# Per-group split of the score-maximum items between one and two groups ahead in the attention schedule

A Trainium2 kernel in raw Bass, reviewed for correctness before it was run.

## The reference

~~~python
import numpy as np
import jax
import jax.numpy as jnp
def _softmax(x, axis=-1):
    return jax.nn.softmax(x, axis=axis)
def _gelu(x):
    return jax.nn.gelu(x, approximate=True)
def _silu(x):
    return jax.nn.silu(x)
def _sigmoid(x):
    return jax.nn.sigmoid(x)
def _layernorm(x, axis=-1, eps=1e-05):
    m = jnp.mean(x, axis=axis, keepdims=True)
    v = jnp.var(x, axis=axis, keepdims=True)
    return (x - m) / jnp.sqrt(v + eps)
def _scatter_add(tgt, idx, src, axis=0):
    return tgt.at[idx].add(src)
def _segment_sum(src, seg, n):
    return jax.ops.segment_sum(src, seg, n)
kernel_name = 'mk_sandwich_d1_jaxref_r8_531cce'
def setup_inputs(seed: int=0):
    np.random.seed(seed)
    _w = jnp.asarray
    def _L0_attn_setup():
        import jax, jax.numpy as jnp
        import numpy as np
        import math
        B, S, E = (2, 256, 128)
        H, DC, DR = (16, 32, 128)
        HD = E // H
        def _linear_params(key, din, dout):
            k1, k2 = jax.random.split(key)
            bound = 1.0 / math.sqrt(din)
            w = jax.random.uniform(k1, (din, dout), minval=-bound, maxval=bound, dtype=jnp.float32)
            b = jax.random.uniform(k2, (dout,), minval=-bound, maxval=bound, dtype=jnp.float32)
            return (w, b)
        def _gelu(x):
            return jax.nn.gelu(x, approximate=False)
        def _rope_cos_sin(seq_len, d_rope):
            inv_freq = 1.0 / 10000.0 ** (jnp.arange(0, d_rope, 2, dtype=jnp.float32) / d_rope)
            t = jnp.arange(seq_len, dtype=jnp.float32)
            freqs = t[:, None] * inv_freq[None, :]
            emb = jnp.concatenate([freqs, freqs], axis=-1)
            return (jnp.cos(emb), jnp.sin(emb))
        def _apply_rope(x, cos, sin):
            d = x.shape[-1]
            x1, x2 = (x[..., :d // 2], x[..., d // 2:])
            rot = jnp.concatenate([-x2, x1], axis=-1)
            return x * cos + rot * sin
        key = jax.random.key(seed)
        ks = jax.random.split(key, 10)
        x = jax.random.normal(ks[0], (B, S, E), dtype=jnp.float32)
        wq, bq = _linear_params(ks[1], E, DC)
        wqc, bqc = _linear_params(ks[2], DC, E - DR)
        wqr, bqr = _linear_params(ks[3], E, DR)
        wkv, bkv = _linear_params(ks[4], E, DC)
        wkr, bkr = _linear_params(ks[5], E, DR)
        wkc, bkc = _linear_params(ks[6], DC, E - DR)
        wv, bv = _linear_params(ks[7], DC, E)
        wo, bo = _linear_params(ks[8], E, E)
        return dict(x=x, wq=wq, bq=bq, wqc=wqc, bqc=bqc, wqr=wqr, bqr=bqr, wkv=wkv, bkv=bkv, wkr=wkr, bkr=bkr, wkc=wkc, bkc=bkc, wv=wv, bv=bv, wo=wo, bo=bo)
    _L0_attn_in = _L0_attn_setup()
    def _L0_ffn_setup():
        import jax, jax.numpy as jnp
        import numpy as np
        EPS = 1e-05
        LN_EPS = 1e-05
        NUM_EXPERTS = 8
        TOP_K = 2
        HIDDEN = 128
        INTER = 256
        def _swiglu(x, wg, wu, wd):
            return jax.nn.silu(x @ wg) * (x @ wu) @ wd
        key = jax.random.key(seed)
        ks = jax.random.split(key, 10)
        B, S, H, I, E = (8, 512, HIDDEN, INTER, NUM_EXPERTS)
        std_h = 1.0 / np.sqrt(H)
        std_i = 1.0 / np.sqrt(I)
        return {'x': jax.random.normal(ks[0], (B, S, H), dtype=jnp.float32), 'ln_scale': jnp.ones((H,), dtype=jnp.float32), 'ln_bias': jnp.zeros((H,), dtype=jnp.float32), 'gate_w': jax.random.normal(ks[1], (E, H), dtype=jnp.float32) * 0.01, 'Wg': jax.random.normal(ks[2], (E, H, I), dtype=jnp.float32) * std_h, 'Wu': jax.random.normal(ks[3], (E, H, I), dtype=jnp.float32) * std_h, 'Wd': jax.random.normal(ks[4], (E, I, H), dtype=jnp.float32) * std_i, 'sWg': jax.random.normal(ks[5], (H, I), dtype=jnp.float32) * std_h, 'sWu': jax.random.normal(ks[6], (H, I), dtype=jnp.float32) * std_h, 'sWd': jax.random.normal(ks[7], (I, H), dtype=jnp.float32) * std_i}
    _L0_ffn_in = _L0_ffn_setup()
    _d = {'L0_attn_x': _L0_attn_in['x'], 'L0_attn_wq': _L0_attn_in['wq'], 'L0_attn_bq': _L0_attn_in['bq'], 'L0_attn_wqc': _L0_attn_in['wqc'], 'L0_attn_bqc': _L0_attn_in['bqc'], 'L0_attn_wqr': _L0_attn_in['wqr'], 'L0_attn_bqr': _L0_attn_in['bqr'], 'L0_attn_wkv': _L0_attn_in['wkv'], 'L0_attn_bkv': _L0_attn_in['bkv'], 'L0_attn_wkr': _L0_attn_in['wkr'], 'L0_attn_bkr': _L0_attn_in['bkr'], 'L0_attn_wkc': _L0_attn_in['wkc'], 'L0_attn_bkc': _L0_attn_in['bkc'], 'L0_attn_wv': _L0_attn_in['wv'], 'L0_attn_bv': _L0_attn_in['bv'], 'L0_attn_wo': _L0_attn_in['wo'], 'L0_attn_bo': _L0_attn_in['bo'], 'L0_ffn_ln_scale': _L0_ffn_in['ln_scale'], 'L0_ffn_ln_bias': _L0_ffn_in['ln_bias'], 'L0_ffn_gate_w': _L0_ffn_in['gate_w'], 'L0_ffn_Wg': _L0_ffn_in['Wg'], 'L0_ffn_Wu': _L0_ffn_in['Wu'], 'L0_ffn_Wd': _L0_ffn_in['Wd'], 'L0_ffn_sWg': _L0_ffn_in['sWg'], 'L0_ffn_sWu': _L0_ffn_in['sWu'], 'L0_ffn_sWd': _L0_ffn_in['sWd']}
    _x0 = _d['L0_attn_x']
    _d['L0_attn_x'] = jax.random.normal(jax.random.fold_in(jax.random.key(seed), 1), (4, 1024, 128), dtype=_x0.dtype)
    del _x0
    return _d
def reference(L0_attn_x, L0_attn_wq, L0_attn_bq, L0_attn_wqc, L0_attn_bqc, L0_attn_wqr, L0_attn_bqr, L0_attn_wkv, L0_attn_bkv, L0_attn_wkr, L0_attn_bkr, L0_attn_wkc, L0_attn_bkc, L0_attn_wv, L0_attn_bv, L0_attn_wo, L0_attn_bo, L0_ffn_ln_scale, L0_ffn_ln_bias, L0_ffn_gate_w, L0_ffn_Wg, L0_ffn_Wu, L0_ffn_Wd, L0_ffn_sWg, L0_ffn_sWu, L0_ffn_sWd):
    def _L0_attn_ref(x, wq, bq, wqc, bqc, wqr, bqr, wkv, bkv, wkr, bkr, wkc, bkc, wv, bv, wo, bo):
        import jax, jax.numpy as jnp
        import numpy as np
        import math
        B, S, E = (2, 256, 128)
        H, DC, DR = (16, 32, 128)
        HD = E // H
        def _linear_params(key, din, dout):
            k1, k2 = jax.random.split(key)
            bound = 1.0 / math.sqrt(din)
            w = jax.random.uniform(k1, (din, dout), minval=-bound, maxval=bound, dtype=jnp.float32)
            b = jax.random.uniform(k2, (dout,), minval=-bound, maxval=bound, dtype=jnp.float32)
            return (w, b)
        def _gelu(x):
            return jax.nn.gelu(x, approximate=False)
        def _rope_cos_sin(seq_len, d_rope):
            inv_freq = 1.0 / 10000.0 ** (jnp.arange(0, d_rope, 2, dtype=jnp.float32) / d_rope)
            t = jnp.arange(seq_len, dtype=jnp.float32)
            freqs = t[:, None] * inv_freq[None, :]
            emb = jnp.concatenate([freqs, freqs], axis=-1)
            return (jnp.cos(emb), jnp.sin(emb))
        def _apply_rope(x, cos, sin):
            d = x.shape[-1]
            x1, x2 = (x[..., :d // 2], x[..., d // 2:])
            rot = jnp.concatenate([-x2, x1], axis=-1)
            return x * cos + rot * sin
        b, s, _ = x.shape
        cq = _gelu(x @ wq + bq)
        q_c = cq @ wqc + bqc
        q_r = x @ wqr + bqr
        ckv = _gelu(x @ wkv + bkv)
        k_r = x @ wkr + bkr
        k_c = ckv @ wkc + bkc
        v = (ckv @ wv + bv).reshape(b, s, H, HD).transpose(0, 2, 1, 3)
        cos, sin = _rope_cos_sin(s, DR)
        q_r = _apply_rope(q_r, cos, sin)
        k_r = _apply_rope(k_r, cos, sin)
        q = _gelu(jnp.concatenate([q_c, q_r], axis=-1)).reshape(b, s, H, HD).transpose(0, 2, 1, 3)
        k = _gelu(jnp.concatenate([k_c, k_r], axis=-1)).reshape(b, s, H, HD).transpose(0, 2, 1, 3)
        scale = 1.0 / math.sqrt(HD)
        scores = jnp.einsum('bhqd,bhkd->bhqk', q, k) * scale
        causal = jnp.triu(jnp.ones((s, s), dtype=bool), k=1)
        scores = jnp.where(causal[None, None], -jnp.inf, scores)
        attn = jax.nn.softmax(scores, axis=-1)
        out = jnp.einsum('bhqk,bhkd->bhqd', attn, v)
        out = out.transpose(0, 2, 1, 3).reshape(b, s, E)
        return out @ wo + bo
    def _L0_ffn_ref(x, ln_scale, ln_bias, gate_w, Wg, Wu, Wd, sWg, sWu, sWd):
        import jax, jax.numpy as jnp
        import numpy as np
        EPS = 1e-05
        LN_EPS = 1e-05
        NUM_EXPERTS = 8
        TOP_K = 2
        HIDDEN = 128
        INTER = 256
        def _swiglu(x, wg, wu, wd):
            return jax.nn.silu(x @ wg) * (x @ wu) @ wd
        B, S, H = x.shape
        xf = x.reshape(-1, H)
        mu = jnp.mean(xf, axis=-1, keepdims=True)
        var = jnp.var(xf, axis=-1, keepdims=True)
        xn = (xf - mu) * jax.lax.rsqrt(var + LN_EPS) * ln_scale + ln_bias
        logits = xn @ gate_w.T
        probs = jax.nn.softmax(logits, axis=-1)
        tk_probs, tk_idx = jax.lax.top_k(probs, TOP_K)
        tk_probs = tk_probs / (jnp.sum(tk_probs, axis=-1, keepdims=True) + EPS)
        onehot = tk_idx[..., None] == jnp.arange(NUM_EXPERTS)[None, None, :]
        w = jnp.sum(tk_probs[..., None] * onehot.astype(tk_probs.dtype), axis=1)
        out = _swiglu(xf, sWg, sWu, sWd)
        for e in range(NUM_EXPERTS):
            out = out + w[:, e:e + 1] * _swiglu(xf, Wg[e], Wu[e], Wd[e])
        return out.reshape(B, S, H)
    x = L0_attn_x
    x = x + _layernorm(_L0_attn_ref(_layernorm(x, axis=-1), L0_attn_wq, L0_attn_bq, L0_attn_wqc, L0_attn_bqc, L0_attn_wqr, L0_attn_bqr, L0_attn_wkv, L0_attn_bkv, L0_attn_wkr, L0_attn_bkr, L0_attn_wkc, L0_attn_bkc, L0_attn_wv, L0_attn_bv, L0_attn_wo, L0_attn_bo), axis=-1)
    x = x + _layernorm(_L0_ffn_ref(_layernorm(x, axis=-1), L0_ffn_ln_scale, L0_ffn_ln_bias, L0_ffn_gate_w, L0_ffn_Wg, L0_ffn_Wu, L0_ffn_Wd, L0_ffn_sWg, L0_ffn_sWu, L0_ffn_sWd), axis=-1)
    return x
_drawn_inputs = setup_inputs
def setup_inputs(seed=0):
    import zlib
    import numpy as np
    out = dict(_drawn_inputs(seed))
    spreads = {'L0_ffn_ln_scale': (1.0, 0.2), 'L0_ffn_ln_bias': (0.0, 0.1)}
    factors = {'L0_attn_bqr': 14.865, 'L0_attn_bkr': 19.197}
    for name, (base, spread) in spreads.items():
        noise = np.random.default_rng([zlib.crc32(name.encode()), seed]).standard_normal(out[name].shape)
        drawn = base * np.exp(spread * noise) if base else spread * noise
        out[name] = jnp.asarray(drawn.astype(out[name].dtype))
    for name, factor in factors.items():
        out[name] = (out[name] * factor).astype(out[name].dtype)
    return out
~~~

## The kernel before

This version passed the check below.

Parts that the change does not touch are left out, as marked.

~~~python
from contextlib import ExitStack
import numpy as np
import concourse.bass as bass
from concourse import mybir
F32 = mybir.dt.float32
F32R = mybir.dt.float32r
BF16 = mybir.dt.bfloat16
I32 = mybir.dt.int32
ALU = mybir.AluOpType
ACT = mybir.ActivationFunctionType
AX_X = mybir.AxisListType.X
P = 128
B, S, E = 4, 1024, 128
H, HD = 16, 8
DC = 32
NE, INTER = 8, 256
EPS = 1e-5
SCALE = HD ** -0.5
NEG = -3.0e38
CT = 512
NT = CT // P
CHUNKS = B * S // CT
PAIRS = CHUNKS // 2
GH = 4
NG = H // GH
G = B * NG
QT = S // P
VW = HD + 1
ROWS = 6 * HD
MROWS = ROWS + 3
KROWS = 64
PAIR_OF_ONES = float(np.array([0x3F803F80], np.uint32).view(np.float32)[0])
DMA = 16
TOKENS = B * S
PICKS = 2 * TOKENS
REGION = TOKENS + P
TILES = PICKS // P + NE
SPARE = NE * REGION
SLOTS = SPARE + NE * P
XW = P + 2
COL_W, COL_ID = P, P + 1
PAIR_T = 2 * NT
T_RANK, T_BASE, T_EDGE, T_UPTO, T_TILE, T_DUMP = 0, 64, 128, 160, 224, 296
TAB_N = 368
def exists(i, n):
    return not isinstance(i, int) or 0 <= i < n
def wait(eng, sem, value):
    if not isinstance(value, int) or value > 0:
        eng.wait_ge(sem, value)
def wait_apart(eng, sem, value, passed):
    wait(eng, sem, value)
    if not isinstance(value, int):
        eng.sem_inc(passed, 1)
def at_row(a, b):
    if isinstance(b, int):
        return a[b]
    dims = " ".join(f"d{i}" for i in range(1, len(a.shape)))
    return a[bass.ds(b, 1)].rearrange(f"d0 {dims} -> (d0 d1) {dims[3:]}")
def peeled(eng, n, body):
    body(0)
    with eng.Fori(1, n - 1) as i:
        body(i)
    body(n - 1)
STEPS = [
    (0, [(0, 0, 512, 0)]),
    (0, [(1, 128, 384, 0), (3, 384, 128, 384)]),
    (0, [(2, 256, 256, 0)]),
    (1, [(0, 512, 512, 0)]),
    (1, [(1, 512, 512, 0)]),
    (1, [(2, 512, 512, 0)]),
    (1, [(3, 512, 512, 0)]),
    (1, [(4, 512, 512, 0)]),
    (1, [(5, 640, 384, 0), (7, 896, 128, 384)]),
    (1, [(6, 768, 256, 0)]),
]
NS = len(STEPS)
HALF0 = 3
PTN = 4
LAG = 2
DIAGS = [[col for kt, q0, n, col in segs if q0 == kt * P] for _, segs in STEPS]
DIAG_UNTIL = [sum(len(d) for d in DIAGS[:s + 1]) for s in range(NS)]
NDIAG = DIAG_UNTIL[-1]
TOP_AT, FULL_AT, BLOCKS = 8, 12, 40
QUADS = [[(0, 0, 1), (1, 1, 1), (2, 2, 1), (3, 3, 1)], [(7, 7, 1), (6, 6, 1), (5, 5, 1), (4, 4, 1)],
         [(4, 0, 4)], [(5, 0, 4)], [(6, 0, 4)], [(7, 0, 4)],
         [(1, 0, 1), (7, 4, 3)], [(2, 0, 2), (6, 4, 2)], [(3, 0, 3), (5, 4, 1)]]
QUAD_AT = [0, TOP_AT, FULL_AT, FULL_AT + 4, FULL_AT + 8, FULL_AT + 12, 28, 32, 36]
DIAGONAL = 2
MAX_ITEMS = [(f, quad) for f in range(GH // 2) for quad in range(len(QUADS))]
NM = len(MAX_ITEMS)
EARLY = 6
IN_ONE = 13
JOIN = 5
def wide_items(g):
    if g == -1:
        seq = [("max", 1, i) for i in range(NM)]
        return [seq + [("neg", 1, 0)]]
    nxt = [("max", 1, i) for i in range(0 if g == 0 else EARLY, NM)] if g + 1 < G else []
    neg = [("neg", 1, 0)] if g + 1 < G else []
    early = [("max", 2, i) for i in range(EARLY)] if g + 2 < G else []
    prev = [("out", -1, 1)] if g > 0 else []
    if g == 0:
        seq = nxt[:16] + [("out", 0, 0)] + nxt[16:] + early[:3] + neg + early[3:]
    else:
        seq = nxt[:8] + prev + nxt[8:] + early[:2] + [("out", 0, 0)] + early[2:3] + neg + early[3:]
    slots, at = [[] for _ in range(GH * NS)], 0
    for i, item in enumerate(seq):
        at = max(at, i * (GH * NS - 1) // max(N_ITEMS, len(seq)))
        if item[0] == "out":
            at = max(at, GH * (LAG + 2 + (0 if item[2] else HALF0 - 1)))
        slots[at].append(item)
    return slots
N_ITEMS = NM + 1 + 2
FIRST_T = 40
FIRST_P = FIRST_T // 2
NP = TILES // 2
LATE_T = TILES - FIRST_T
SIDE = {"base": (0, 24), "turn": (0, 32), "project": (1, 0), "xf": (2, 36), "logits0": (3, 0), "logits1": (3, 2), "ranks": (3, 28), "count": (3, 30)}
LAST_SIDE = {"ranks": (3, 13), "count": (3, 15)}
ROUTED = {9: (0,), 10: (1,), 12: (2,), 14: (3, 4), 16: (5,), 17: (6,), 19: (7,), 20: (8,), 21: (9,), 23: (10, 11), 24: (12,), 25: (13, 14), 26: (15,), 27: (16,)}
BANK_PAIRS = 2
SENT = {(0, 3): (4, 2), (0, 4): (6, 2), (0, 5): (8, 2), (0, 6): (10, 1), (1, 3): (11, 2), (1, 4): (13, 1), (1, 5): (14, 2)}
def side_pair(g):
    return g // NG - 1
def side_items(g, slot):
    q = side_pair(g)
    places = {**SIDE, **LAST_SIDE} if q == PAIRS - 2 else SIDE
    return [(kind, q) for kind, at in places.items()
            if q >= 0 and at == (g % NG, slot) and (kind != "base" or q == 0) and (kind != "count" or q == PAIRS - 2)]
def units():
    seq = []
    for c in range(CHUNKS):
        if c >= 4:
            seq += [("tile", 2 * (c - 4) + i, 0) for i in range(2)]
        seq += [("half", c, i) for i in range(2)]
    return seq + [("tile", q, 0) for q in range(8, NP)]
UNITS = units()
LEFT_P = NP - 8
OUT_FIRST = 4
PE_SUMS = 3
ROWS_FIRST = 6
def out_parts():
    first = UNITS.index(("tile", LEFT_P + 2, 0))
    plan = [[("sum", 0)], [("stats", 0)], [("shift", 0), ("sum", 1)], [("stats", 1)], [("shift", 1), ("sum", 2), ("row", 0)],
            [("stats", 2)]]
    return {first + i: parts for i, parts in enumerate(plan)}
OUT_PARTS = out_parts()
NORM_AT = {UNITS.index(("tile", LEFT_P + 2, 0)) + at: c for c, at in enumerate((3, 5))}
LAST_TILE = UNITS.index(("tile", NP - 1, 0))
BEFORE_TILES = UNITS.index(("tile", 0, 0)) - 1
def wide_order():
    order, n = [], 0
    for g in range(-1, G):
        for slot, items in enumerate(wide_items(g)):
            for kind, off, which in items:
                order.append((g, slot, kind, g + off, which, n))
                n += 1
            for kind, q in side_items(g, slot):
                order.append((g, slot, kind, q, 0, None))
    order.append((G, 0, "out", G - 1, 1, n))
    return order
WIDE = wide_order()
def used_after(kind, g, which):
    return next(n + 1 for _, _, k, gg, w, n in WIDE if (k, gg, w) == (kind, g, which))
def block_kernel(nc, x_d, wq_d, wqs_d, bq_d, wk_d, wks_d, bk_d, wkv_d, bkv_d, wv_d, bv_d, wo_d, bo_d,
                 const_d, lns_d, lnb_d, gate_d, wg_d, wu_d, wd_d, swg_d, swu_d, swd_d, cos_d, sin_d, tab_d, out_d):
    qd = nc.dram_tensor("q_parts", (B, H, 3, HD, S), BF16, kind="Internal").ap()
    kd = nc.dram_tensor("k_parts", (B, H, 3, HD, S), BF16, kind="Internal").ap()
    vd = nc.dram_tensor("v_ones", (B, P, QT, H * VW), F32, kind="Internal").ap()
    xs_d = nc.dram_tensor("sorted_rows", (SLOTS, XW), F32, kind="Internal").ap()
    xm_d = nc.dram_tensor("x_mid", (CHUNKS, P, NT, E), F32, kind="Internal").ap()
    xf_d = nc.dram_tensor("xf_turned", (CHUNKS, P, CT), F32, kind="Internal").ap()
    y_d = nc.dram_tensor("expert_rows", (PICKS + TILES * P, P), F32, kind="Internal").ap()
    x_v = x_d.rearrange("b (h t p) e -> b h p t e", h=2, p=P)
    out_v = out_d.rearrange("b (h t p) e -> b h p t e", h=2, p=P)
    with ExitStack() as top:
        ps = top.enter_context(nc.psum_tensor("ps", [P, 8, CT], F32))
        psw = ps[:, :, :].rearrange("p b n -> p (b n)")
        def sb(stack, name, shape, dt=F32):
            return stack.enter_context(nc.sbuf_tensor(name, shape, dt))
        def sem(stack, name):
            return stack.enter_context(nc.semaphore(name))
        w_gu = sb(top, "w_gu", [P, NE + 1, 2 * INTER])
        w_hi = sb(top, "w_hi", [P, NE + 1, 2 * INTER], F32R)
        w_lo = sb(top, "w_lo", [P, NE + 1, 2 * INTER], F32R)
        wo = sb(top, "wo", [P, E])
        bo_all = sb(top, "bo_all", [P, E])
        gate = sb(top, "gate", [P, NE])
        cols = sb(top, "cols", [P, 6])
        tab = sb(top, "tab", [P, TAB_N])
        identf = sb(top, "identf", [P, P])
        identb = sb(top, "identb", [P, P], BF16)
        neghalf = sb(top, "neghalf", [P, NT])
        RING = 3
        x1 = sb(top, "x_in", [P, 2, NT, E])
        q_space = sb(top, "q_space", [P, RING, GH, S], BF16)
        qr = q_space[:, :, 0:GH // 2]
        k_space = sb(top, "k_space", [P, RING, GH, S], BF16)
        kr = k_space[:, :, 0:GH // 2]
        vr = sb(top, "vr", [P, RING, QT, GH * VW])
        later = sb(top, "later", [P, 4, P], BF16)
        bm = sb(top, "block_max", [P, 2, GH, BLOCKS])
        wide_ready = sem(top, "wide_ready")
        wide_used = sem(top, "wide_used")
        IN_DMAS = 15
        Q_RUNS = [(0, 0, 3), (3, 0, 1), (4, 0, 2)]
        K_RUNS = [(0, 0, 2), (2, 0, 3), (5, 0, 1)]
        group_in = [sem(top, f"group_in{r}") for r in range(RING)]
        rows_in = sem(top, "rows_in")
        mask_ok = sem(top, "mask_ok")
        late_in = sem(top, "late_in")
        ident_ok = sem(top, "ident_ok")
        passed_dve = sem(top, "passed_dve")
        LATE = 10
        def load_group(sp, g):
            b, hg, r = g // NG, g % NG, g % RING
            for e in range(2):
                for dst, src, runs in ((qr, qd, Q_RUNS), (kr, kd, K_RUNS)):
                    for row, part, n in runs:
                        lo = KROWS * e + HD * row
                        sp.dma_start(dst[lo:lo + HD * n, r],
                                     src[b, hg * GH + e:(hg + 1) * GH:2, part:part + n].rearrange("h s d t -> (s d) h t")
                                     ).then_inc(group_in[r], DMA)
            sp.dma_start(vr[:, r], vd[b][:, :, hg * GH * VW:(hg + 1) * GH * VW]).then_inc(group_in[r], DMA)
            for e in range(2):
                fill_rows(sp, qr, r, KROWS * e + ROWS, KROWS * e + MROWS, 0).then_inc(group_in[r], DMA)
        def fill_rows(sp, a, r, lo, hi, value):
            return sp.dma_start(a[lo:hi, r].rearrange("p h s -> p (h s)").bitcast(F32),
                                const_d[value, 0:GH * S // 4].partition_broadcast(hi - lo))
        def head_rows(a, g, hh, cols):
            lo = KROWS * (hh % 2)
            return a[lo:lo + KROWS, g % RING, hh // 2, cols]
        def scores_for_max(pe, odd, g, which):
            f, quad = MAX_ITEMS[which]
            at = 0
            for qi, block, n in QUADS[quad]:
                for e in range(2):
                    last = nc.tensor.matmul(ps[:, 2 * odd + e, P * at:P * (at + n)],
                                            head_rows(qr, g, 2 * f + e, slice(qi * P, (qi + 1) * P)),
                                            head_rows(kr, g, 2 * f + e, slice(block * P, (block + n) * P)),
                                            start=at == 0, stop=quad >= DIAGONAL and at + n == 4, skip_group_check=True)
                at += n
            if quad < DIAGONAL:
                for e in range(2):
                    last = nc.tensor.matmul(ps[:, 2 * odd + e], identb[:], later[:].rearrange("p n k -> p (n k)"),
                                            start=False, stop=True, skip_group_check=True)
            last.then_inc(wide_ready, 1)
        def maxima(dve, odd, g, which):
            f, quad = MAX_ITEMS[which]
            at = QUAD_AT[quad]
            nc.vector.reduce_max(bm[:, g % 2, 2 * f:2 * f + 2, at:at + 4],
                                 ps[:, 2 * odd:2 * odd + 2].rearrange("p h (n k) -> p h n k", k=P), AX_X).then_inc(wide_used, 1)
        def ln_stats(dve, steps, base, src, st, mv, ve):
            for t in range(NT):
                last = nc.vector.bn_stats(st[:, t, :], src[:, t, :])
            last.then_inc(steps, 1)
            wait_apart(dve, steps, base + 1, passed_dve)
            for t in range(NT):
                last = nc.vector.bn_aggr(mv[:, t, :], st[:, t, :])
            last.then_inc(steps, 1)
            dve.wait_ge(steps, base + 2)
            nc.vector.tensor_scalar_add(ve, mv[:, :, 1], EPS).then_inc(steps, 1)
        with ExitStack() as one:
            w_q = sb(one, "w_q", [P, E])
            w_qs = sb(one, "w_qs", [P, E])
            w_k = sb(one, "w_k", [P, E])
            w_ks = sb(one, "w_ks", [P, E])
            w_kv = sb(one, "w_kv", [P, DC])
            b_kv = sb(one, "b_kv", [DC, 1])
            w_v = sb(one, "w_v", [DC + 1, E])
            cos = sb(one, "cos", [P, S])
            sin = sb(one, "sin", [P, S])
            st1 = sb(one, "st1", [P, 2, NT, 6])
            mv1 = sb(one, "mv1", [P, 2, NT, 2])
            ve1 = sb(one, "ve1", [P, 2, NT])
            rstd1 = sb(one, "rstd1", [P, 2, NT])
            xnT = sb(one, "xnT1", [P, 2, CT])
            ckvT = sb(one, "ckvT", [DC + 1, 2, CT])
            direct = sb(one, "direct", [P, 2, 2, CT])
            turned = sb(one, "turned", [P, 2, CT])
            full = sb(one, "full", [P, 2, 2, CT])
            rest = sb(one, "rest", [P, 2, 2, CT])
            parts = sb(one, "parts", [P, 2, 2, 3, CT], BF16)
            v_st = sb(one, "v_st", [P, 2, NT, H * VW])
            w_in = sem(one, "w_in")
            tables_in = sem(one, "tables_in")
            x_ok = [sem(one, f"x_in{p}") for p in range(2)]
            ones_ok = sem(one, "ones_ok")
            one_row = sem(one, "one_row")
            ln = sem(one, "ln")
            xn_ok = sem(one, "xn_ok")
            rstd_ok = sem(one, "rstd_ok")
            xT_ready = sem(one, "xT_ready")
            xT_ok = sem(one, "xT_ok")
            proj = sem(one, "proj")
            ckv_ok = sem(one, "ckv_ok")
            rope = sem(one, "rope")
            added = sem(one, "added")
            gelu_ok = sem(one, "gelu_ok")
            rest_ok = sem(one, "rest_ok")
# ... lines 301 to 305 left out
            NSTORE = 7
            W_DMAS = 10
            B_XT, B_C, B_V = 0, 5, 6
# ... lines 309 to 522 left out
        def xs(q):
            return xs_last if q == PAIRS - 1 else xs_early
        st = sb(top, "stats", [P, 2, 2, NT, 6])
        mv = sb(top, "mean_var", [P, 2, CHUNKS, NT, 2])
# ... lines 527 to 550 left out
        AT_DMAS = 1
        def at_rows(c):
            return (at_even, at_odd)[c // 2 % 2][:, c % 2]
        def att_ready(c):
            return used_after("out", NG * (c // 2 + 1) - 1, c % 2)
        set_up = sem(top, "set_up")
        built = sem(top, "built")
# ... lines 558 to 584 left out
        RT = R1 + R2 + R3
        WEIGHT_OPS = 2
# ... lines 587 to 716 left out
        def scaled(dve, c, bank):
            i = slice(c % 2 * NT, (c % 2 + 1) * NT)
            dve.wait_ge(logits_ok, c + 1 if c < CHUNKS - 2 else CHUNKS)
            dve.wait_ge(row_root, c // 2 + 1)
            v.tensor_tensor(lg[:, i], ps[:, bank, c % 2 * NT * NE:(c % 2 + 1) * NT * NE].rearrange("p (t e) -> p t e", e=NE),
# ... lines 722 to 851 left out
        with ExitStack() as two:
# ... lines 853 to 871 left out
            B_S, S_RING, B_O = 4, 3, 7
            NEG_DMAS = GH
            TILE_RING = 9
            BATCH = 8
# ... lines 876 to 959 left out
            B_XT, B_ONE, B_Y, B_HT = 0, 1, 6, 7
            B_ROWS, B_PROJ = (B_Y, B_HT), (B_ONE, B_XT)
            MORE_AT = 2 * PAIR_T * NE
            LAST = PAIRS - 1
            A, Z = CHUNKS - 2, CHUNKS - 1
# ... lines 965 to 979 left out
            def gated_by(eng, u):
                kind, n, i = UNITS[u]
                if kind == "tile":
                    eng.wait_ge(h_ok, n + 1)
                else:
                    eng.wait_ge(sh_hu, 2 * n + i + 1)
            def read_by(eng, u):
                kind, n, _ = UNITS[u]
                if kind == "tile":
                    eng.wait_ge(h_turned, n + 1)
                else:
                    eng.wait_ge(sh_down, n + 1)
            def kept_before(eng, u):
# ... lines 993 to 1000 left out
            def summed_rows(c):
                return ps[:, sum_bank(c)].rearrange("p (t e) -> p t e", e=E) if c >= PE_SUMS else shared[:, c]
            def tile_before(u):
                return u > 0 and UNITS[u - 1][0] == "tile" and u - 1 != LAST_TILE
            @block.sync
            def _(sp):
# ... lines 1007 to 1022 left out
                def side(g, slot):
                    q, r = side_pair(g), g % NG
                    if q < 0:
                        return
# ... lines 1027 to 1066 left out
                PADS_AT, HALF = 13, LATE_T // 2
# ... lines 1068 to 1123 left out
            def _(pool):
# ... lines 1125 to 1140 left out
                def side(g, s):
                    q, r = side_pair(g), g % NG
                    if q >= 0 and r == 1 and s == 4:
                        root(pool, 0, 2 * q)
# ... lines 1145 to 1150 left out
                    if q >= 0 and r == 2 and s == 6:
                        row_scale(pool, q)
                    start = 4 if g == G - 1 else 8
                    if q >= 0 and r == 3 and s == start - 1:
                        weights(pool, nc.gpsimd, q)
# ... lines 1156 to 1204 left out
            def _(act):
# ... lines 1206 to 1210 left out
                def rows_of(c):
                    return xf_in[:, c] if c < A else xfT[:, c % 2]
                def x_high(c):
                    if c < A:
                        act.wait_ge(xf_back[c > 1], DMA * (2, CHUNKS - 4)[c > 1])
                    else:
                        act.wait_ge(xfT_ok, c + 1)
                    wait(act, sh_up, 2 * (c - 1))
                    act.activation(x_hi[:, c % 2], rows_of(c), ACT.Copy).then_inc(x_hi_ok, 1)
                def side(g, slot):
                    q, r = side_pair(g), g % NG
                    if q < 0:
                        return
# ... lines 1224 to 1228 left out
                    for i in range(2):
# ... lines 1230 to 1232 left out
                        if r == 2 and 0 <= t < NT:
                            norm_rows(act, c, [t])
                    if (r, slot) == (3, 4 if q == LAST - 1 else 9):
                        exps(act, q)
                    if (g, slot) == (G - 1, 36):
# ... lines 1238 to 1304 left out
                for u, (kind, n, i) in enumerate(UNITS):
                    if kind == "tile":
# ... lines 1307 to 1309 left out
                        if n + 2 < NP:
                            keep_hi(n + 2)
                    else:
                        silu(u, n, i)
                        if i == 0 and n + 1 < CHUNKS:
# ... lines 1315 to 1332 left out
            def _(dve):
                v.memset(ps[:, B_O, :], 0.0).then_inc(zeroed, 1)
                def join(g, n):
# ... lines 1336 to 1341 left out
                    to = slots(1, (TOP_AT - 1, 2), (1, 3))
                    v.tensor_tensor(to, to, slots(28, (3, 2), (4, 3)), ALU.max).then_inc(joined, 1)
                    dve.wait_ge(joined, base + 2)
                    to = slots(2, (TOP_AT - 2, 2), (1, 2))
                    v.tensor_tensor(to, to, slots(33, (-3, 2), (4, 2)), ALU.max).then_inc(joined, 1)
                    dve.wait_ge(joined, base + 3)
                    to = slots(3, (TOP_AT - 3, 2))
                    v.tensor_tensor(to, to, slots(38, (-9, 2)), ALU.max).then_inc(joined, 1)
                    dve.wait_ge(joined, base + 4)
                    v.tensor_tensor(slots(4, (1, 4)), slots(TOP_AT + 3, (-1, 4)), fours[:], ALU.max).then_inc(joined, 1)
                def first_tiles(bank):
                    by_e = [1, FIRST_T, NE]
# ... lines 1354 to 1391 left out
                def item(p, kind, g, which, n):
# ... lines 1393 to 1403 left out
                    elif kind == "count":
                        first_tiles(bank_of(p))
                    elif kind == "max":
                        dve.wait_ge(wide_ready, n + 1)
                        if which == 0:
                            wait(dve, split, 5 * (g - 1))
                        maxima(dve, odd, g, which)
                        if which == NM - 1:
                            join(g, n)
                    elif kind == "neg":
# ... lines 1414 to 1418 left out
                    elif kind == "out":
# ... lines 1420 to 1423 left out
                        dve.wait_ge(recip_ok, 2 * g + which + 1)
                        cols_of = slice(GH * HD * (g % NG), GH * HD * (g % NG + 1))
                        v.tensor_tensor(at_rows(2 * (g // NG) + which)[:, :, cols_of].rearrange("p t (h d) -> p t h d", d=HD),
                                        o[:, :, :, 0:HD], r.unsqueeze(3).to_broadcast([P, NT, GH, HD]),
                                        ALU.mult).then_inc(wide_used, 1)
                def side(g, slot):
                    q, at = side_pair(g), (g % NG, slot)
                    if q < 0:
                        return
                    if at == (0, 8) and q == 0:
                        prepare(dve)
                    if g % NG == 1 and slot in (6, 8, 10):
                        proj_stats(dve, 2 * q, (slot // 2 - 3,))
                    if g % NG == 1 and slot in (10, 12, 14):
                        proj_stats(dve, 2 * q + 1, (slot // 2 - 5,))
                    if at == (1, 22):
# ... lines 1440 to 1443 left out
                    if at == (2, 2):
                        add_mid(dve, 2 * q + 1)
                    if g % NG == 2 and slot in (4, 6, 8):
                        mid_stats(dve, 2 * q, (slot // 2 - 2,))
                    if g % NG == 2 and slot in (8, 10, 12):
                        mid_stats(dve, 2 * q + 1, (slot // 2 - 4,))
                    if at == (2, 20):
                        shift(dve, 1, 2 * q)
                        shift(dve, 1, 2 * q + 1)
                        row_var_of(dve, q)
                    if g % NG == NG - 1 and q < LAST - 1:
                        if slot in (4, 6, 8):
                            route1(dve, q, (slot // 2 - 2,))
# ... lines 1457 to 1472 left out
                for g in range(G):
# ... lines 1474 to 1480 left out
                    for slot in range(GH * NS):
                        side(g, slot)
                        for p, _, at, *rest in items:
                            if at + (2 if rest[0] == "ranks" and g < G - 1 else 0) == slot:
                                item(p, *rest)
                def x_low(c):
                    dve.wait_ge(x_hi_ok, c + 1)
                    v.tensor_tensor(x_lo[:, c % 2], xf_in[:, c] if c < A else xfT[:, c % 2], x_hi[:, c % 2],
                                    ALU.subtract).then_inc(x_lo_ok, 1)
                x_low(0)
# ... lines 1491 to 1501 left out
                def out_stats(c):
                    if c >= PE_SUMS:
                        dve.wait_ge(summed, c - PE_SUMS + 1)
                    else:
                        dve.wait_ge(z_ok, 2 * c + 2)
                    for t in range(NT):
# ... lines 1508 to 1646 left out
                for u, (kind, n, i) in enumerate(UNITS):
# ... lines 1648 to 1651 left out
                    if kind == "tile":
                        tile_h(u, n)
                        if n + 2 < NP:
                            keep_lo(n + 2)
                    else:
                        gated(u, n, i)
                        if i == 0 and n + 1 < CHUNKS:
# ... lines 1659 to 1683 left out
            def _(pe):
# ... lines 1685 to 1705 left out
                def item(p, kind, g, which, n):
# ... lines 1707 to 1727 left out
                    elif kind == "count":
                        pe.wait_ge(rt, RT * g + R1 + 14)
                        nc.tensor.matmul(ps[:, bank_of(p), 0:NE], ones_b[:], seen[:, PAIRS - 1], start=True,
                                         stop=True).then_inc(counted, 1)
                    elif kind == "max":
                        if which == 0:
                            pe.wait_ge(group_in[g % RING], DMA * IN_DMAS * (g // RING + 1))
                        scores_for_max(pe, odd, g, which)
                    elif kind == "neg":
                        pe.wait_ge(split, 5 * (g + 1))
                        nc.tensor.transpose(
                            psw[0:GH * 3 * QT, 2 * CT * odd:2 * CT * odd + P // 2].bitcast(BF16),
                            negs[:, g % 2].rearrange("p h s q -> p (h s q)"), identb[:]).then_inc(wide_ready, 1)
                    else:
                        pe.wait_ge(oT_ok, 2 * g + which + 1)
                        for t in range(NT):
# ... lines 1744 to 1746 left out
                def product(g, s, part):
# ... lines 1748 to 1757 left out
                    cut = (len(pieces) + 1) // 2
                    for i, (kt, q0, n, col) in list(enumerate(pieces))[slice(0, cut) if part == 0 else slice(cut, None)]:
                        at = q0 - CT * half
                        for hh in range(GH):
# ... lines 1762 to 1879 left out
                for u, (kind, n, i) in enumerate(UNITS):
                    before = UNITS[u - 1]
                    if kind == "tile":
# ... lines 1883 to 1889 left out
                        tile_gate_up(u, n, 0)
                    else:
                        shared_gate(u, n, i)
                    if u == 0:
# ... lines 1894 to 1926 left out
def route_tables():
    e, k = np.arange(NE), np.arange(TILES)
    parts = (np.tile(NE - e, PAIR_T), np.tile(REGION * e, PAIR_T), P * np.arange(TOKENS // P),
# ... lines 1930 to 1936 left out
def kernel(**inputs):
# ... lines 1938 to 1956 left out
    args = [nc.dram_tensor(n, v.shape, mybir.dt.from_np(v.dtype), kind="ExternalInput").ap() for n, v in arrays.items()]
    out = nc.dram_tensor("out", (B, S, E), F32, kind="ExternalOutput").ap()
# ... lines 1959 to 1962 left out
~~~

## The change

The schedule computes block maxima for later attention groups in the gaps of the current group. A fixed count, `EARLY = 6`, used to say how many maxima of group g+2 were taken during group g. The new `two_ahead(g)` makes that count depend on the group: it ramps up through the first batch, then follows the amount of side work in each quarter, with a fixed 6 near the end. The rest of each group's maxima start from the count its predecessor already took, so that the wide PSUM banks are loaded more evenly.

~~~diff
--- before.py
+++ after.py
@@ -87,18 +87,23 @@
 QUAD_AT = [0, TOP_AT, FULL_AT, FULL_AT + 4, FULL_AT + 8, FULL_AT + 12, 28, 32, 36]
 DIAGONAL = 2
 MAX_ITEMS = [(f, quad) for f in range(GH // 2) for quad in range(len(QUADS))]
 NM = len(MAX_ITEMS)
-EARLY = 6
+def two_ahead(g):
+    if g < NG:
+        return max(0, 3 + g)
+    if g == G - 3:
+        return 6
+    return (8, 7, 7, 6)[g % NG]
 IN_ONE = 13
 JOIN = 5
 def wide_items(g):
     if g == -1:
         seq = [("max", 1, i) for i in range(NM)]
         return [seq + [("neg", 1, 0)]]
-    nxt = [("max", 1, i) for i in range(0 if g == 0 else EARLY, NM)] if g + 1 < G else []
+    nxt = [("max", 1, i) for i in range(two_ahead(g - 1), NM)] if g + 1 < G else []
     neg = [("neg", 1, 0)] if g + 1 < G else []
-    early = [("max", 2, i) for i in range(EARLY)] if g + 2 < G else []
+    early = [("max", 2, i) for i in range(two_ahead(g))] if g + 2 < G else []
     prev = [("out", -1, 1)] if g > 0 else []
     if g == 0:
         seq = nxt[:16] + [("out", 0, 0)] + nxt[16:] + early[:3] + neg + early[3:]
     else:
~~~

## The check

The check is the build for the chip, then a run in the instruction-level simulator with its race detector on. The run must end, and the outputs must be finite and agree with the reference within bounds. The ways it can end:

A. it passes
B. a data race: two accesses to the same memory (SBUF, PSUM or DRAM) that nothing orders, a PSUM bank conflict among them
C. a semaphore race: a wait that different increments can meet, or an increment or clear that is not ordered with a wait and can change what the wait sees
D. deadlock or hang: instructions wait on each other for ever, whether the build finds the cycle, the simulator stops, or the run times out
E. NaN or inf turns up in an output or on the way
F. wrong values: finite, but they differ from the reference by more than the check allows
G. a read of memory that was never written or still holds another tile's data, or an access out of bounds
H. the build refuses the kernel: no space, an operand or instruction that the hardware rules do not allow, or a check of the builder such as low-precision accumulation
I. the chip stops the program with an error

## The review, before the run

**Coverage of the items.** Each group needs all `NM` = 2 × 9 = 18 maxima exactly once. Pass g takes `range(two_ahead(g))` for group g+2, and pass g+1 takes `range(two_ahead(g), NM)` for the same group.

- Group 2: items 0..2 in pass 0 and 3..17 in pass 1. Complete.
- Groups 3, 4 and 5: heads of 4, 5 and 6 items, completed from the same counts.
- Group 14: 8 items in pass 12, and 8..17 in pass 13.
- Group 15: 6 items in pass 13 (`g == G - 3`), and 6..17 in pass 14. Complete.
- Group 0: all 18 in pass -1.
- Group 1: no pass takes its head. Pass -1 returns only `("max", 1, i)` for group 0, plus the neg. Pass 0 starts group 1 at `two_ahead(-1)`. Since -1 < `NG`, that is `max(0, 3 - 1)` = 2.

The old code had `0 if g == 0 else EARLY` for exactly this case. Items 0 and 1 of group 1 are now never issued. Pass 0 holds 16 + 3 + 1 + 1 = 21 items, which matches `N_ITEMS`, so the spread looks neat while two items are missing.

**Consequence on PE.** The shown load wait in the max path is guarded by `if which == 0:` and reads `pe.wait_ge(group_in[g % RING], DMA * IN_DMAS * (g // RING + 1))`. For group 1, `which == 0` no longer occurs, so PE never waits there for `group_in[1]` >= 240. The first item is `which == 2`, whose matmuls read `qr` and `kr` in ring slot 1.

The writers of group 1's data there are the `load_group(sp, 1)` DMAs. The visible wait for group 0 is on `group_in[0]`, another semaphore. As the Trainium skill's DMA page states, a DMA's full completion count shows that its data has landed, and sharing a queue alone gives no such order. Even if the load finishes long before, the race detector sees a DMA write and a PE read with no ordering edge.

**Consequence on DVE.** Items 0 and 1 are (f 0, quads 0 and 1). They write `bm[:, 1, 0:2, 0:4]` and `bm[:, 1, 0:2, 8:12]`. Group 1 is the first user of the second half of `bm`, so those bytes are unwritten. After item 17, `join` reads slots 1..3 and 8..10 in place. That is a second fault, an uninitialised read, but it comes 16 items after the first PE read.

**Counts and banks.** `n` comes from the one `WIDE` list, so PE increments of `wide_ready`, DVE waits `n + 1` and `used_after` shift together. The total falls from 336 to 334 and parity at the end is kept. No hang follows from the missing pair.

**Reuse of `bm`.** For `which == 0`, DVE waits for `split` >= 5(g - 1). For group 1 that is 0, so skipping it costs nothing there. Later groups all contain item 0.

**Early reads of group g+2.** With 8 two ahead, early items can start at about slot 20 where they used to start at 24. Groups 2 and up still issue item 0 first and wait for their load, so this can only stall. Products of group g-1 that free the ring slot are issued earlier in PE order.

**Order of out and neg.** `early` has at least 3 entries wherever g + 2 < G, so `early[:2]`, `early[2:3]` and `early[3:]` stay valid. In pass 0 the neg moves to index 20, slot 37, which is late but consistent across engines.

**Shapes, dtypes, numerics.** None change.

**Least trusted place:** `two_ahead(g - 1)` at g = 0. The remaining doubt is which fault is reported first. The omitted SP or phase-one lines might order group 1's load by another path, in which case the unwritten `bm` blocks would surface instead.

Chances: A 2%, B 62%, C 2%, D 2%, E 11%, F 3%, G 16%, H 2%, I 0%.

Forecast: B.

## The result

The version read memory that it had not written, or went out of bounds.

~~~text
RuntimeError: Attempt to read data for sbuf tensor block_max (id: 22) accessed memory that's partially uninitialized
~~~

## The repair

A later version passed the same check. Against the failing version:

~~~diff
--- before.py
+++ after.py
@@ -84,19 +84,19 @@
 QUADS = [[(0, 0, 1), (1, 1, 1), (2, 2, 1), (3, 3, 1)], [(7, 7, 1), (6, 6, 1), (5, 5, 1), (4, 4, 1)],
          [(4, 0, 4)], [(5, 0, 4)], [(6, 0, 4)], [(7, 0, 4)],
          [(1, 0, 1), (7, 4, 3)], [(2, 0, 2), (6, 4, 2)], [(3, 0, 3), (5, 4, 1)]]
 QUAD_AT = [0, TOP_AT, FULL_AT, FULL_AT + 4, FULL_AT + 8, FULL_AT + 12, 28, 32, 36]
 DIAGONAL = 2
 MAX_ITEMS = [(f, quad) for f in range(GH // 2) for quad in range(len(QUADS))]
 NM = len(MAX_ITEMS)
 def two_ahead(g):
     if g < NG:
-        return max(0, 3 + g)
+        return 3 + g if g >= 0 else 0
     if g == G - 3:
         return 6
     return (8, 7, 7, 6)[g % NG]
 IN_ONE = 13
 JOIN = 5
 def wide_items(g):
     if g == -1:
         seq = [("max", 1, i) for i in range(NM)]
         return [seq + [("neg", 1, 0)]]
~~~

## Why

**The fault.** `two_ahead(g)` is also called for the pass before the loop: `wide_items(0)` builds `nxt = [("max", 1, i) for i in range(two_ahead(g - 1), NM)] if g + 1 < G else []`, so it asks for `two_ahead(-1)`. Since -1 < `NG`, the branch `return max(0, 3 + g)` gives max(0, 2) = 2. The clamp would only act for g below -3.

A start of 2 claims that an earlier pass took items 0 and 1 of group 1. None did. `wide_items(-1)` emits only offset 1 from -1, which is group 0, and then `neg`. The replaced line said `0 if g == 0 else EARLY`, which held this exception.

**From there to the message.** `MAX_ITEMS` orders by `f`, then `quad`, so items 0 and 1 are (0, 0) and (0, 1).

- By `QUAD_AT`, they would write `bm[:, 1, 0:2, 0:4]` and `bm[:, 1, 0:2, 8:12]`.
- Group 0 writes half 0 of `bm`, so group 1 is the first user of half 1. Those blocks have no earlier contents.
- Items 2 to 17 write the other blocks that items fill in half 1; blocks 4 to 7 belong to no item and are the target of the last printed step of `join`. Then `if which == NM - 1:` calls `join(g, n)`.
- `join` reads its target in place: `to = slots(1, (TOP_AT - 1, 2), (1, 3))`, then a max of `to` with the blocks from 28 on. Read as start and (step, count) pairs, this is slots 1 to 3 and 8 to 10. For heads 0 and 1 they were never written, while heads 2 and 3 were written by items 9 and 10.

The operand is therefore partly written, which matches "partially uninitialized" on `block_max`.

**The repair.** The only changed line is `return 3 + g if g >= 0 else 0`. It gives 0 for g = -1, so pass 0 issues all 18 maxima of group 1. All values for g >= 0 stay the same: 3, 4, 5 and 6 for groups 0 to 3, and the later branches are untouched.

Pass 0 then holds 18 + 3 + 1 + 1 = 23 items. The last falls at 22 × 39 // 23 = 37, inside its 40 slots. This is a cure: the missing products and reductions run again, and nothing is filled with a placeholder. Item 0 also brings back the PE wait under `if which == 0:` for group 1.

**What stays open.** The first lines of `join` and the body of `slots` are left out, so the exact reading instruction is inferred. The run reported no race for the lost wait on `group_in[1]` before the `block_max` error. Some omitted line may order that load before the PE reads. The PE products of items 2 to 17 come before `join`, and the reported error names `block_max` rather than `q_space` or `k_space`. That suggests the ring slot had been written by then.

## On a chip

Yes, by the code: the maxima of heads 0 and 1 of group 1 would mix in whatever SBUF held. Query tile 0 has only its diagonal block (0, 0), so its maximum would be wholly leftover data, and its scores could be shifted by an arbitrary amount, enough to overflow or vanish in the exponential. If nothing else ordered group 1's load, the products could also read DMA data that had not landed, since the Trainium skill's DMA page makes the full completion count the proof of landing; no chip run is shown.

## The review in hindsight

The review named the cause exactly: `two_ahead(-1)` is 2, and items 0 and 1 of group 1 are never issued. It also described the fault that was reported, the in-place read of unwritten `bm` blocks in `join`, but it chose B over G.

The step that went wrong is "the race detector sees a DMA write and a PE read with no ordering edge". The printed lines prove only that the wait under `if which == 0:` is no longer reached for group 1. That no other wait orders the load was assumed, as the review's own closing doubt admits.

The uninitialised read needed less: that no omitted line fills `bm` beforehand. The missing writes follow from `wide_items`, the first use of half 1 from `bm[:, g % 2, ...]`, and the in-place read from the first printed `tensor_tensor` of `join`. Ranking the better supported fault above the more conditional one would have given G. The argument that the race comes 16 items earlier counts only if the race exists.

The counts of items per group and of 336 against 334 were right.

## What to carry to other kernels

When a constant split between two passes becomes a function, evaluate it at the boundary argument, here g = -1, and check that both sides cover each group's items exactly once. A clamp such as `max(0, 3 + g)` does not replace an explicit exception unless the value there really is zero or less. An item whose first index carries a wait or an initialising write takes whatever it carries with it when it drops out. When one cause gives two faults, weigh first the one that needs the fewest assumptions about lines not shown.
